# A change to a kernel

A Trainium2 kernel in raw Bass. Each change is traced through the code before it is run; then its result is given, and at the end why.

## The inputs

From the reference program:

~~~python
kernel_name = 'mk_flamingo_gated_d1_seqx_r4_f06d11'
~~~

The reference program's inputs, by name, type and shape:

~~~text
x: float32 [128, 128, 256]
ctx_768: float32 [128, 128, 192]
mask_BxS2_bf1: bool [128, 128]
g_xattn: float32 [1]
g_ffn: float32 [1]
L0_xattn_Wq: float32 [256, 256]
L0_xattn_Wk: float32 [192, 256]
L0_xattn_Wv: float32 [192, 256]
L0_xattn_Wo: float32 [256, 256]
L0_ffn_W1: float32 [1024, 256]
L0_ffn_b1: float32 [1024]
L0_ffn_W2: float32 [256, 1024]
L0_ffn_b2: float32 [256]
~~~

## The kernel

This version passes the check below. Parts that the changes do not touch are left out, as marked.

~~~python
from contextlib import ExitStack
import concourse.bass as bass
from concourse import mybir
F32 = mybir.dt.float32
F16 = mybir.dt.float16
BF16 = mybir.dt.bfloat16
I32 = mybir.dt.int32
U8 = mybir.dt.uint8
ACT = mybir.ActivationFunctionType
ALU = mybir.AluOpType
# ... lines 11 to 20 stand in the diff
    def after(self, k):
        s = self.parity + k
        return Group(self.half + s // 2, s % 2)
    @property
    def n(self):
        return self.half * 2 + self.parity
    def batch(self, b):
        return self.half * 4 + (2 * self.parity + b)
def bass_gated_cross_attention_ternary_ffn(
    nc: bass.Bass, x, ctx_in, mask, g_xattn, g_ffn, wq, wk, wv, wo, w1, b1, w2, b2, out
):
    B, S, D = x.shape
    C = ctx_in.shape[2]
    FF = w1.shape[0]
    P = 128
    HD = D // HEADS
    KD = D // P
    C1 = C - P
    T = 2 * S
    NG = B // 2
    UH = 4
    UNITS = HEADS // UH
    VC = 2 * HD + 1
    FB = FF // P
    QB = 4
# ... lines 46 to 51 left out
    HBUF = 4
# ... lines 53 to 56 left out
    with ExitStack() as top:
        def sem(name):
            return top.enter_context(nc.semaphore(name))
        def sb(name, shape, dt, where=top):
            return where.enter_context(nc.sbuf_tensor(name, shape, dt))
        xres = sb("xres", [P, B, D], F32)
        ident = sb("ident", [P, P], F32)
        ident16 = sb("ident16", [P, P], F16)
        ones = sb("ones", [P, P], F32)
        gates = sb("gates", [P, 4], F32)
        stats = sb("stats", [P, QB, 6], F32)
        meanvar = sb("meanvar", [P, QB, 2], F32)
# ... lines 69 to 76 stand in the diff
        wo_sb = sb("wo_sb", [P, KD, D], F32, one)
        maskT = sb("maskT", [P, B], F32, one)
        vmask = sb("vmask", [P, B], F32, one)
        escale = sb("escale", [P, B], F32, one)
        masks = [sb(f"masks{p}", [P, 4], F32, one) for p in range(2)]
        ctx_sb = [sb(f"ctx_sb{p}", [P, 2, C], F32, one) for p in range(2)]
        xln = sb("xln", [P, 2, D], F32, one)
        xlnT = sb("xlnT", [P, KD, T], F32, one)
        ctxT = sb("ctxT", [P, 2, T], F32, one)
        q16 = sb("q16", [P, 2, KD, T], F16, one)
        k16 = sb("k16", [P, 2, KD, T], F16, one)
# ... lines 88 to 95 stand in the diff
        rsum = sb("rsum", [P, 2, HEADS], F32, one)
        attn = [sb(f"attn{p}", [P, HEADS, HD], F32, one) for p in range(2)]
        attnT = sb("attnT", [P, KD, S], F32, one)
        one.close()
        two = ExitStack()
        w1T = sb("w1T", [P, KD, FF], F16, two)
# ... lines 102 to 111 left out
        yln = sb("yln", [P, QB, D], F32, two)
# ... lines 113 to 117 left out
        bank = [top.enter_context(nc.psum_tensor(f"bank{i}", [P, 512], F32)) for i in range(8)]
        tr_bank, pj_bank = bank[0], bank[1]
        sm_bank, st_bank, pv_bank = bank[2:4], bank[4:6], bank[6:8]
# ... lines 121 to 123 left out
        weights_in = sem("weights_in")
# ... lines 125 to 134 left out
        x_in = [sem(f"x_in{p}") for p in range(2)]
        ctx_loaded = [sem(f"ctx_loaded{p}") for p in range(2)]
        ln_step = sem("ln_step")
        ln_done = sem("ln_done")
        x_transposed, xT_copied = sem("x_transposed"), sem("xT_copied")
        ctx_transposed, ctxT_copied = sem("ctx_transposed"), sem("ctxT_copied")
        q_made, q_high, q_split = sem("q_made"), sem("q_high"), sem("q_split")
        k_made, k_high, k_split = sem("k_made"), sem("k_high"), sem("k_split")
        v_made, v_high, v_split = sem("v_made"), sem("v_high"), sem("v_split")
# ... lines 144 to 148 left out
        max_transposed, maxT_copied = sem("max_transposed"), sem("maxT_copied")
        max_moved = [sem(f"max_moved{b}") for b in range(2)]
        scored, exp_done, prob_split = sem("scored"), sem("exp_done"), sem("prob_split")
        weighed, sums_inverted, norm_read, norm_done = (
            sem("weighed"), sem("sums_inverted"), sem("norm_read"), sem("norm_done"))
        attn_transposed, attnT_copied = sem("attn_transposed"), sem("attnT_copied")
        projected, x1_done = sem("projected"), sem("x1_done")
# ... lines 156 to 159 left out
        y_step, y_done = sem("y_step"), sem("y_done")
        y_transposed, y_high, y_split = sem("y_transposed"), sem("y_high"), sem("y_split")
# ... lines 162 to 179 left out
        def load_x(sp, g):
            sp.dma_start(xres[:, bass.ds(g.batch(0), 2), :], x_v[:, bass.ds(g.batch(0), 2), :]).then_inc(
                x_in[g.parity], 16)
        def load_ctx(sp, g):
            sp.dma_start(ctx_sb[g.parity][:], ctx_v[:, bass.ds(g.batch(0), 2), :]).then_inc(
                ctx_loaded[g.parity], 16)
        def sp_group(sp, g, left):
            first = isinstance(g.half, int) and g.n == 0
# ... lines 188 to 193 left out
            if left >= 3:
                sp.wait_ge(ln_done, x_past)
                load_x(sp, g.after(3))
                sp.wait_ge(ctx_transposed, split)
                load_ctx(sp, g.after(3))
            if left >= 1:
                move_heads(sp, g.after(1), split, scores_before)
            move_max(sp, g, 1, max_b1)
# ... lines 202 to 218 stand in the diff
            for b in range(2):
# ... lines 220 to 226 stand in the diff
            for k in range(KD):
                last = pe.matmul(pj_bank[:, m * T:(m + 1) * T], wq_sb[:, k, m * P:(m + 1) * P],
                                 xlnT[:, k, :], start=(k == 0), stop=(k == KD - 1))
            if m == KD - 1:
                last.then_inc(q_made, 1)
        def project_k(pe, g, pj_free):
            pe.wait_ge(*pj_free)
            pe.wait_ge(ctxT_copied, g.n + 1)
            for m in range(KD):
                for k, rows in enumerate((P, C1)):
                    last = pe.matmul(pj_bank[:, m * T:(m + 1) * T], wk_sb[0:rows, k, m * P:(m + 1) * P],
                                     ctxT[0:rows, k, :], start=(k == 0), stop=(k == 1))
            last.then_inc(k_made, 1)
            return k_split, g.n + 1
        def project_v(pe, g, pj_free):
            pe.wait_ge(*pj_free)
            pe.wait_ge(ctxT_copied, g.n + 1)
            for b in range(2):
                for k, rows in enumerate((P, C1)):
                    last = pe.matmul(pj_bank[:, b * D:(b + 1) * D], ctxT[0:rows, k, b * S:(b + 1) * S],
                                     wv_sb[0:rows, k, :], start=(k == 0), stop=(k == 1))
            last.then_inc(v_made, 1)
            return v_split, g.n + 1
        def rough_scores(pe, g, b, u):
            n = g.batch(b) * UNITS + u
            if not (isinstance(n, int) and n < 2):
                pe.wait_ge(max_taken, n - 1)
            if b == 0 and u == 0:
                pe.wait_ge(k_moved[g.parity], 16 * 3 * (g.half + 1))
                pe.wait_ge(q_moved[g.parity], 16 * 3 * (g.half + 1))
            cols = slice(b * S, (b + 1) * S)
            for c in range(UH):
                last = pe.matmul(sm_bank[u % 2][:, c * S:(c + 1) * S],
                                 q_rows[g.parity][0:HD, u * UH + c, cols],
# ... lines 261 to 272 stand in the diff
                pe.wait_ge(max_moved[b], 16 * (g.n + 1))
            if not (isinstance(n, int) and n < 2):
                pe.wait_ge(exp_done, n - 1)
            cols = slice(b * S, (b + 1) * S)
            for c in range(UH):
                last = pe.matmul(st_bank[u % 2][:, c * S:(c + 1) * S],
                                 k_rows[g.parity][0:SR, u * UH + c, cols],
                                 q_rows[g.parity][0:SR, u * UH + c, cols], start=True, stop=True)
            last.then_inc(scored, 1)
        def weigh(pe, g, b, u):
            n = g.batch(b)
            half, c0 = u // 2, u % 2 * UH
            pe.wait_ge(prob_split, n * UNITS + (u + 1))
            if b == 0 and u == 0:
                pe.wait_ge(v_split, g.n + 1)
            if u % 2 == 0 and not (isinstance(n, int) and n == 0):
                pe.wait_ge(norm_read, n * 2 + (half - 1))
# ... lines 290 to 315 stand in the diff
            pe.transpose(st_bank[0][:, 0:B], maskT[:], ident[:]).then_inc(mask_transposed, 1)
            pe.wait_ge(mask_copied, 1)
# ... lines 318 to 324 stand in the diff
                project_q(pe, g0, m)
            tr = transpose_ctx(pe, g0, tr)
            pj = project_k(pe, g0, (q_split, 1))
            pj = project_v(pe, g0, pj)
            tr = transpose_ctx(pe, g1, tr)
            pj = project_k(pe, g1, pj)
            tr = transpose_x(pe, g1, tr)
            pe.wait_ge(*pj)
            for m in range(KD):
                project_q(pe, g1, m)
            for u in range(UNITS):
                rough_scores(pe, g0, 0, u)
            transpose_max(pe, g0, 0, tr)
# ... lines 338 to 393 stand in the diff
                act.wait_ge(q_made, g.n)
            act.copy(xlnT[:].rearrange("p k t -> p (k t)"), tr_bank[:]).then_inc(xT_copied, 1)
        def copy_ctxT(act, g):
            act.wait_ge(ctx_transposed, g.n + 1)
            if not (isinstance(g.half, int) and g.n == 0):
                act.wait_ge(v_made, g.n)
            act.copy(ctxT[:, 0, :], tr_bank[:, 0:T])
            act.copy(ctxT[0:C1, 1, :], tr_bank[0:C1, T:2 * T]).then_inc(ctxT_copied, 1)
        def high_q(act, g):
            act.wait_ge(q_made, g.n + 1)
            if not (isinstance(g.half, int) and g.n == 0):
                before = Group(g.half - 1, 1) if g.parity == 0 else Group(g.half, 0)
                act.wait_ge(q_moved[before.parity], 16 * 3 * (before.half + 1))
            act.copy(q16[:, 0].rearrange("p k t -> p (k t)"), pj_bank[:]).then_inc(q_high, 1)
        def high_k(act, g):
            act.wait_ge(k_made, g.n + 1)
            if not (isinstance(g.half, int) and g.n == 0):
                before = Group(g.half - 1, 1) if g.parity == 0 else Group(g.half, 0)
                act.wait_ge(k_moved[before.parity], 16 * 3 * (before.half + 1))
            act.copy(k16[:, 0].rearrange("p k t -> p (k t)"), pj_bank[:]).then_inc(k_high, 1)
        def high_v(act, g):
            act.wait_ge(v_made, g.n + 1)
            if not (isinstance(g.half, int) and g.n < 2):
                act.wait_ge(weighed, 2 * UNITS * (g.n - 1))
            act.wait_ge(masks_picked, g.n + 1)
            for b in range(2):
                last = act.activation(v16[g.parity][:, b, :, 0:HD],
                                      pj_bank[:, b * D:(b + 1) * D].rearrange("p (h d) -> p h d", h=HEADS),
                                      ACT.Identity, bias=0.0, scale=masks[g.parity][:, b:b + 1])
            last.then_inc(v_high, 1)
        def copy_maxT(act, g, b):
            n = g.batch(b)
            act.wait_ge(max_transposed, n + 1)
            if not (isinstance(g.half, int) and g.n == 0):
                act.wait_ge(max_moved[b], 16 * g.n)
            act.copy(smaxT[b][:],
                     tr_bank[0:2 * HEADS, 0:S // 2].bitcast(F16)).then_inc(maxT_copied, 1)
# ... lines 431 to 439 stand in the diff
            if not (isinstance(n, int) and n == 0):
                act.wait_ge(projected, n)
            act.copy(attnT[:].rearrange("p k t -> p (k t)"), tr_bank[:, 0:KD * S]).then_inc(attnT_copied, 1)
        def act_first(act):
            act.wait_ge(gates_in, 32)
            act.activation(gates[:, 2:4], gates[:, 0:2], ACT.Tanh).then_inc(gates_set, 1)
            g0, g1 = Group(0, 0), Group(0, 1)
# ... lines 447 to 451 left out
            copy_ctxT(act, g1)
            high_k(act, g1)
            copy_xT(act, g1)
            high_q(act, g1)
            copy_maxT(act, g0, 0)
# ... lines 457 to 534 stand in the diff
                              q16[:, 0].rearrange("p k t -> p (k t)"),
                              ALU.subtract).then_inc(q_split, 1)
        def low_k(dve, g):
            dve.wait_ge(k_high, g.n + 1)
            dve.tensor_tensor(k16[:, 1].rearrange("p k t -> p (k t)"), pj_bank[:],
                              k16[:, 0].rearrange("p k t -> p (k t)"),
                              ALU.subtract).then_inc(k_split, 1)
        def pick_masks(dve, g):
            if not (isinstance(g.half, int) and g.n < 2):
                dve.wait_ge(exp_done, 2 * UNITS * (g.n - 1))
            dve.tensor_scalar(masks[g.parity][:, 0:2], vmask[:, bass.ds(g.batch(0), 2)], 1.0, None, ALU.mult)
            dve.tensor_scalar(masks[g.parity][:, 2:4], escale[:, bass.ds(g.batch(0), 2)], 1.0, None,
                              ALU.mult).then_inc(masks_picked, 1)
        def low_v(dve, g):
            dve.wait_ge(v_high, g.n + 1)
            for b in range(2):
                dve.tensor_copy(v16[g.parity][:, b, :, 2 * HD:VC],
                                masks[g.parity][:, b:b + 1].unsqueeze(2).to_broadcast([P, HEADS, 1]))
                last = dve.scalar_tensor_tensor(
# ... lines 554 to 557 left out
        def take_max(dve, g, b, u):
            n = g.batch(b) * UNITS + u
            dve.wait_ge(rough_scored, n + 1)
            dve.tensor_reduce(smax[:, b, u * UH:(u + 1) * UH],
                              sm_bank[u % 2][:].rearrange("p (h j) -> p h j", h=UH), AX.X,
                              ALU.max).then_inc(max_taken, 1)
        def split_max(dve, g, b):
            n = g.batch(b)
            dve.wait_ge(max_taken, (n + 1) * UNITS)
            dve.tensor_scalar(smax16[:, b, 0:HEADS], smax[:, b, :], 1.0 / MAX_UNIT, None,
                              ALU.mult).then_inc(max_rounded, 1)
            dve.wait_ge(max_rounded, n + 1)
            dve.scalar_tensor_tensor(smax16[:, b, HEADS:2 * HEADS], smax[:, b, :], 1.0 / MAX_UNIT,
                                     smax16[:, b, 0:HEADS], ALU.mult, ALU.subtract).then_inc(max_split, 1)
        def normalise(dve, n, b, half):
            hb = HEADS // 2
            heads = slice(half * hb, (half + 1) * hb)
            dve.wait_ge(weighed, n * UNITS + 2 * (half + 1))
            if not (isinstance(n, int) and n < 2):
                dve.wait_ge(attn_transposed, n - 1)
            pv = pv_bank[half][:, 0:hb * VC].rearrange("p (h c) -> p h c", h=hb)
            dve.reciprocal(rsum[:, b, heads], pv[:, :, 2 * HD])
            dve.tensor_reduce(attn[b][:, heads, :],
                              pv[:, :, 0:2 * HD].rearrange("p h (two d) -> p h d two", two=2), AX.X,
                              ALU.add).then_inc(norm_read, 1)
            dve.wait_ge(norm_read, n * 2 + (half + 1))
            dve.tensor_tensor(attn[b][:, heads, :], attn[b][:, heads, :],
                              rsum[:, b, heads].unsqueeze(2).to_broadcast([P, hb, HD]),
                              ALU.mult).then_inc(norm_done, 1)
# ... lines 587 to 593 stand in the diff
            dve.memset(ones[:], 1.0).then_inc(consts_set, 1)
# ... lines 595 to 602 stand in the diff
                    rows = C1 if raw is wk_raw and k == 1 else P
                    for m in range(KD):
                        last = dve.tensor_copy(
                            w[0:rows, k, m * P:(m + 1) * P].rearrange("p (d j) -> p d j", d=HD),
                            raw[0:rows, k, :].rearrange("p (j m d) -> p m d j", m=KD, d=HD)[:, m])
                    last.then_inc(weights_permuted, 1)
            dve.wait_ge(mask_transposed, 1)
            dve.tensor_copy(vmask[:], st_bank[0][:, 0:B]).then_inc(mask_copied, 1)
            dve.wait_ge(mask_counted, 1)
            dve.tensor_scalar(maskT[:], st_bank[1][:, 0:B], 0.5, None, ALU.is_lt)
            dve.tensor_scalar(escale[:], st_bank[1][:, 0:B], 0.5, SCALE, ALU.is_gt, ALU.mult).then_inc(mask_f32, 1)
            dve.wait_ge(mask_f32, 2)
            dve.tensor_tensor(vmask[:], vmask[:], maskT[:], ALU.max).then_inc(mask_set, 1)
            dve.wait_ge(mask_set, 1)
            dve.wait_ge(gates_set, 1)
            pick_masks(dve, g0)
# ... lines 619 to 673 stand in the diff
                for u in range(UNITS):
                    low_prob(pool, g, b, u)
        def over_pairs(engine, do, pairs, apart=1):
            for s in range(2):
                do(engine, Group(0, s), 2 * pairs - 1 - s)
# ... lines 679 to 684 left out
        def over_groups(engine, do, apart=1):
            over_pairs(engine, do, NG // 2, apart)
# ... lines 687 to 709 left out
        def prepare_weights_pe(pe):
            pe.wait_ge(w_step, 2)
            pe.wait_ge(x1_done, B)
            pe.matmul(h_bank[0][:, 0:2], ones[:], wstat[:, 0:2], start=True, stop=True).then_inc(w_summed, 1)
            n = 0
            for i, (tern, rows, cols) in enumerate(((w1_t, FB, KD), (w2_t, KD, FB))):
                pe.wait_ge(w_ternary, i + 1)
                for c in range(cols):
                    for r in range(rows):
# ... lines 719 to 721 left out
                        last = pe.transpose(y_bank[0][q % 2][:].bitcast(F16)[:, o * P:(o + 1) * P],
                                            tern[:, r, c * P:(c + 1) * P], ident16[:])
                        n += 1
                        if o == 7:
                            last.then_inc(w_transposed, 1)
        def prepare_weights_act(act):
            flat = [w1T[:, k, :] for k in range(KD)] + [
                w2T[:, 4 * q:4 * q + 4, :].rearrange("p f d -> p (f d)") for q in range(FB // 4)]
# ... lines 730 to 750 stand in the diff
                if not (isinstance(g.half, int) and g.n == 0):
                    pe.wait_ge(y_split, KD * g.n)
                for b in range(QB):
                    last = pe.transpose(yt_bank[k][:, b * S:(b + 1) * S], yln[:, b, k * P:(k + 1) * P], ident[:])
                last.then_inc(y_transposed, 1)
        def high_y(act, g):
            for k in range(KD):
                act.wait_ge(y_transposed, KD * g.n + (k + 1))
# ... lines 759 to 761 left out
        def low_y(dve, g):
            for k in range(KD):
                dve.wait_ge(y_high, KD * g.n + (k + 1))
                dve.tensor_tensor(y16[g.parity][:, 1, k, :], yt_bank[k][:], y16[g.parity][:, 0, k, :],
                                  ALU.subtract).then_inc(y_split, 1)
        def hidden(pe, g, f):
            n = g.n * FB + f
            if f == 0:
                pe.wait_ge(y_split, KD * (g.n + 1))
# ... lines 771 to 773 left out
            for k in range(KD):
                for part in range(2):
                    last = pe.matmul(h_bank[f % 2][:], w1T[:, k, f * P:(f + 1) * P], y16[g.parity][:, part, k, :],
# ... lines 777 to 790 left out
        def second(pe, g, f):
# ... lines 792 to 795 left out
            for b in range(QB):
                o = y_bank[g.parity][b // 2][:, (b % 2) * D:(b % 2 + 1) * D]
                high = hid[f % HBUF][:].bitcast(BF16)[:, 2 * b * S + 1:2 * (b + 1) * S:2]
                pe.matmul(o, high, w2T[:, f, :], start=(f == 0 and b % 2 == 0), stop=False, skip_group_check=True)
                last = pe.matmul(o, hidl[f % HBUF][:, b * S:(b + 1) * S], w2T[:, f, :], start=False,
                                 stop=(f == FB - 1), skip_group_check=True)
            last.then_inc(h_used, 1)
        def pe_step(pe, g, left):
            first = isinstance(g.half, int) and g.n == 0
# ... lines 805 to 820 left out
        def add_y(dve, g):
# ... lines 822 to 825 left out
            for b in range(QB):
                o = y_bank[g.parity][b // 2][:, (b % 2) * D:(b % 2 + 1) * D]
                dve.scalar_tensor_tensor(ystage[g.parity][:, b, :], o, gate_f,
                                         xres[:, bass.ds(g.n * QB + b, 1), :].rearrange("p o d -> p (o d)"),
                                         ALU.mult, ALU.add).then_inc(y_added, 1)
        def dve_step(dve, g, left):
# ... lines 832 to 839 stand in the diff
                    low_y(dve, g.after(1))
            if left == 0:
                add_y(dve, g)
        def pool_step(pool, g, left):
            pool.wait_ge(y_done, QB * (g.n + 1))
            rows = xres[:, bass.ds(g.n * QB, QB), :]
            pool.tensor_tensor(rows, rows, b2g[:].unsqueeze(1).to_broadcast([P, QB, D]), ALU.add).then_inc(biased, 1)
        def sp_step(sp, g, left):
            sp.wait_ge(y_added, QB * (g.n + 1))
            sp.dma_start(out_v[:, bass.ds(g.n * QB, QB), :], ystage[g.parity][:]).then_inc(y_out[g.parity], 16)
        block = top.enter_context(nc.Block())
        @block.sync
        def _(sp):
            sp.dma_start(escale[:].bitcast(U8)[:, 0:S], mask).then_inc(mask_in, 16)
# ... lines 854 to 860 stand in the diff
            sp.dma_start(wv_sb[0:C1, 1, :], wv[P:C, :]).then_inc(weights_in, 16)
            sp.dma_start(wo_sb[:], wo.rearrange("(k p) n -> p k n", p=P)).then_inc(weights_in, 16)
            load_ctx(sp, Group(0, 1))
            sp.dma_start(gates[:, 0:1], g_xattn.partition_broadcast(P)).then_inc(gates_in, 16)
            sp.dma_start(gates[:, 1:2], g_ffn.partition_broadcast(P)).then_inc(gates_in, 16)
            sp.wait_ge(ln_done, 2)
# ... lines 867 to 873 left out
            sp.wait_ge(x1_done, B)
# ... lines 875 to 902 left out
        def _(act):
            act_first(act)
            over_groups(act, act_group)
            prepare_weights_act(act)
            high_y(act, Group(0, 0))
            steps(act, act_step)
# ... lines 909 to 919 stand in the diff
        "L0_xattn_Wo", "L0_ffn_W1", "L0_ffn_b1", "L0_ffn_W2", "L0_ffn_b2"]
_OUTS = [((128, 128, 256), "float32")]
def kernel(**inputs):
    import numpy as _np
# ... lines 924 to 928 left out
    for name in _INS:
        a = _np.ascontiguousarray(inputs[name])
        arrays[f"in_{name}_dram"] = a
        args.append(nc.dram_tensor(f"in_{name}_dram", a.shape, _mybir.dt.from_np(a.dtype), kind="ExternalInput").ap())
    for i, (shape, dtype) in enumerate(_OUTS):
        dt = _mybir.dt.from_np(_np.dtype(dtype))
        args.append(nc.dram_tensor(f"out_{i}_dram", shape, dt, kind="ExternalOutput").ap())
# ... lines 936 to 939 left out
~~~

## The check

Each version is built for the chip and then run in the instruction-level simulator with its race detector on. The run must end, and the outputs must be finite and agree with the reference within bounds. A version can fail by a data race, a semaphore race, a deadlock, NaN or inf, wrong values, a read of memory that it has not written, or a refusal by the build. The simulator fills memory that was never written with NaN and refuses most reads of bytes that still belong to an earlier tile. The race detector takes semaphore waits and drains, with what follows from them, as order. Queue order serves between TensorE's matmuls and transposes, except in the row-tile case below; on another engine it does not order a compute instruction's write after an earlier compute instruction's read, whatever the distance. It also counts as data races, when nothing orders them, two engines on one PSUM bank and 32-partition quadrant, reads included; two matmuls from different row tiles of one tiling mode into one bank and quadrant; and two Pool instructions in which different Q7 cores both read or both write the same 16 partitions, the cores being counted from each operand's start partition. A wait on an engine's compute instruction covers its earlier compute instructions. Most reads of SBUF or PSUM bytes last written under another tensor's name are refused, padding included.

## Change 1, to the kernel above

~~~diff
--- before.py
+++ after.py
@@ -11,10 +11,10 @@
 AX = mybir.AxisListType
 HEADS = 16
 EPS = 1e-5
-LN_PARTS = 4
 NEWTON = 3
+LN_B = 7
 RSQRT_SEED = float(0x5F3759DF)
-LN_STEPS = 4 + 3 * NEWTON
+LN_PARTS = 5 + 3 * NEWTON
 class Group:
     def __init__(self, half, parity):
         self.half, self.parity = half, parity
@@ -69,8 +69,6 @@
         rstd = sb("rstd", [P, 3, QB], F32)
         gate_x, gate_f = gates[:, 2:3], gates[:, 3:4]
         one = ExitStack()
-        wq_raw = sb("wq_raw", [P, KD, D], F32, one)
-        wk_raw = sb("wk_raw", [P, 2, D], F32, one)
         wq_sb = sb("wq_sb", [P, KD, D], F32, one)
         wk_sb = sb("wk_sb", [P, 2, D], F32, one)
         wv_sb = sb("wv_sb", [P, 2, D], F32, one)
@@ -88,8 +86,10 @@
         q_rows = [sb(f"q_rows{p}", [SR, HEADS, T], F16, one) for p in range(2)]
         k_rows = [sb(f"k_rows{p}", [64, HEADS, T], F16, one) for p in range(2)]
         v16 = [sb(f"v16_{p}", [P, 2, HEADS, VC], F16, one) for p in range(2)]
-        prob = [sb(f"prob{p}", [P, UH * S], F32, one) for p in range(2)]
-        probl = [sb(f"probl{p}", [P, UH * S], F16, one) for p in range(2)]
+        prob = [sb(f"prob{p}", [P, UH * S], F32, one) for p in range(UNITS)]
+        probl = [sb(f"probl{p}", [P, UH * S], F16, one) for p in range(UNITS)]
+        wq_raw = prob[0][:].rearrange("p (k n) -> p k n", k=KD)
+        wk_raw = prob[1][:].rearrange("p (k n) -> p k n", k=2)
         smax = sb("smax", [P, 2, HEADS], F32, one)
         smax16 = sb("smax16", [P, 2, 2 * HEADS], F16, one)
         smaxT = [sb(f"smaxT{p}", [2 * HEADS, S], F16, one) for p in range(2)]
@@ -202,17 +202,18 @@
             if left >= 1:
                 move_max(sp, g.after(1), 0, max_b0)
         def transpose_x(pe, g, tr_free):
-            pe.wait_ge(*tr_free)
+            for busy in tr_free:
+                pe.wait_ge(*busy)
             pe.wait_ge(ln_done, 2 * (g.n + 1))
             for k in range(KD):
                 for b in range(2):
                     last = pe.transpose(tr_bank[:, k * T + b * S:k * T + (b + 1) * S],
                                         xln[:, b, k * P:(k + 1) * P], ident[:])
             last.then_inc(x_transposed, 1)
-            return xT_copied, g.n + 1
+            return [(xT_copied, g.n + 1)]
         def transpose_ctx(pe, g, tr_free):
-            if tr_free:
-                pe.wait_ge(*tr_free)
+            for busy in tr_free:
+                pe.wait_ge(*busy)
             pe.wait_ge(ctx_loaded[g.parity], 16 * (g.half + 1))
             for b in range(2):
                 pe.transpose(tr_bank[:, b * S:(b + 1) * S], ctx_sb[g.parity][:, b, 0:P], ident[:])
@@ -220,7 +221,7 @@
                 last = pe.transpose(tr_bank[0:C1, T + b * S:T + (b + 1) * S],
                                     ctx_sb[g.parity][:, b, P:C], ident[:])
             last.then_inc(ctx_transposed, 1)
-            return ctxT_copied, g.n + 1
+            return [(ctxT_copied, g.n + 1)]
         def project_q(pe, g, m):
             if m == 0:
                 pe.wait_ge(xT_copied, g.n + 1)
@@ -261,12 +262,13 @@
                                  k_rows[g.parity][0:HD, u * UH + c, cols], start=True, stop=True)
             last.then_inc(rough_scored, 1)
         def transpose_max(pe, g, b, tr_free):
-            pe.wait_ge(*tr_free)
+            for busy in tr_free:
+                pe.wait_ge(*busy)
             n = g.batch(b)
             pe.wait_ge(max_split, n + 1)
             pe.transpose(tr_bank[0:2 * HEADS, 0:S // 2].bitcast(F16), smax16[:, b, :],
                          ident16[:]).then_inc(max_transposed, 1)
-            return maxT_copied, n + 1
+            return [(maxT_copied, n + 1)]
         def scores(pe, g, b, u):
             n = g.batch(b) * UNITS + u
             if u == 0:
@@ -290,26 +292,28 @@
             for c in range(UH):
                 o = pv_bank[half][:, (c0 + c) * VC:(c0 + c + 1) * VC]
                 v = v16[g.parity][:, b, u * UH + c, :]
-                high = prob[u % 2][:].bitcast(BF16)[:, 2 * c * S + 1:2 * (c + 1) * S:2]
+                high = prob[u][:].bitcast(BF16)[:, 2 * c * S + 1:2 * (c + 1) * S:2]
                 pe.matmul(o, high, v, start=True, stop=False)
-                last = pe.matmul(o, probl[u % 2][:, c * S:(c + 1) * S], v, start=False, stop=True)
+                last = pe.matmul(o, probl[u][:, c * S:(c + 1) * S], v, start=False, stop=True)
             last.then_inc(weighed, 1)
         def transpose_attn(pe, n, b, tr_free):
-            pe.wait_ge(*tr_free)
+            for busy in tr_free:
+                pe.wait_ge(*busy)
             pe.wait_ge(norm_done, 2 * n + 2)
             for k in range(KD):
                 last = pe.transpose(tr_bank[:, k * S:(k + 1) * S],
                                     attn[b][:].rearrange("p h d -> p (h d)")[:, k * P:(k + 1) * P], ident[:])
             last.then_inc(attn_transposed, 1)
-            return attnT_copied, n + 1
-        def project_out(pe, n, pj_free):
-            pe.wait_ge(*pj_free)
+            return [(attnT_copied, n + 1)]
+        def project_out(pe, n, tr_free):
+            for busy in tr_free:
+                pe.wait_ge(*busy)
             pe.wait_ge(attnT_copied, n + 1)
             for k in range(KD):
-                last = pe.matmul(pj_bank[:, 0:D], attnT[:, k, :], wo_sb[:, k, :], start=(k == 0),
+                last = pe.matmul(tr_bank[:, 0:D], attnT[:, k, :], wo_sb[:, k, :], start=(k == 0),
                                  stop=(k == KD - 1))
             last.then_inc(projected, 1)
-            return x1_done, n + 1
+            return [(x1_done, n + 1)]
         def pe_first(pe):
             pe.wait_ge(consts_set, NC_SETS)
             pe.wait_ge(mask_f32, 1)
@@ -318,7 +322,7 @@
             pe.matmul(st_bank[1][:, 0:B], ones[:], vmask[:], start=True, stop=True).then_inc(mask_counted, 1)
             g0, g1 = Group(0, 0), Group(0, 1)
             pe.wait_ge(ln_done, 2)
-            tr = transpose_x(pe, g0, (ln_done, 2))
+            tr = transpose_x(pe, g0, [])
             pe.wait_ge(weights_in, 16 * 6)
             pe.wait_ge(weights_permuted, 4)
             for m in range(KD):
@@ -338,56 +342,63 @@
         def pe_group(pe, g, left):
             first = isinstance(g.half, int) and g.n == 0
             g1, g2 = g.after(1), g.after(2)
-            tr = (maxT_copied, g.batch(0) + 1)
-            pj = (q_split, g.n + 2) if left >= 1 else (x1_done, g.batch(0) - 1)
-            for u in range(UNITS):
-                if u == 0:
-                    rough_scores(pe, g, 1, 0)
-                    rough_scores(pe, g, 1, 1)
-                elif u < UNITS - 1:
-                    rough_scores(pe, g, 1, u + 1)
-                scores(pe, g, 0, u)
-                if u == 0 and left >= 1:
-                    pj = project_v(pe, g1, pj)
-                if u == 1 and not first:
-                    tr = transpose_attn(pe, g.batch(0) - 1, 1, tr)
-                if u == UNITS - 1:
-                    tr = transpose_max(pe, g, 1, tr)
-                if u:
-                    weigh(pe, g, 0, u - 1)
-                if u == 2 and not first:
-                    pj = project_out(pe, g.batch(0) - 1, pj)
-                if u == 2 and left >= 2:
-                    tr = transpose_ctx(pe, g2, tr)
+            before = g.after(-1)
+            tr = [(maxT_copied, 1)] if first else [(x1_done, g.batch(0) - 1)]
+            rough_scores(pe, g, 1, 0)
+            rough_scores(pe, g, 1, 1)
+            scores(pe, g, 0, 0)
+            if not first:
+                weigh(pe, before, 1, 2)
             if left >= 2:
-                pj = project_k(pe, g2, pj)
-            weigh(pe, g, 0, UNITS - 1)
-            for u in range(UNITS):
-                if u == 0:
-                    if left >= 1:
-                        rough_scores(pe, g1, 0, 0)
-                        rough_scores(pe, g1, 0, 1)
-                elif u < UNITS - 1 and left >= 1:
-                    rough_scores(pe, g1, 0, u + 1)
-                scores(pe, g, 1, u)
-                if u == 0 and left >= 2:
-                    tr = transpose_x(pe, g2, tr)
-                if u == 1:
-                    tr = transpose_attn(pe, g.batch(0), 0, tr)
-                if u == UNITS - 1 and left >= 1:
-                    transpose_max(pe, g1, 0, tr)
-                if u:
-                    weigh(pe, g, 1, u - 1)
-                if u == 2:
-                    pj = project_out(pe, g.batch(0), pj)
+                tr = transpose_ctx(pe, g2, tr)
+            rough_scores(pe, g, 1, 2)
+            scores(pe, g, 0, 1)
+            if not first:
+                weigh(pe, before, 1, 3)
+            if left >= 1:
+                project_v(pe, g1, (q_split, g.n + 2))
+            rough_scores(pe, g, 1, 3)
+            scores(pe, g, 0, 2)
+            weigh(pe, g, 0, 0)
+            if not first:
+                tr = transpose_attn(pe, g.batch(0) - 1, 1, tr)
+            scores(pe, g, 0, 3)
+            weigh(pe, g, 0, 1)
+            tr = transpose_max(pe, g, 1, tr)
             if left >= 2:
-                pe.wait_ge(*pj)
+                project_k(pe, g2, (v_split, g.n + 2))
+            if not first:
+                tr = project_out(pe, g.batch(0) - 1, tr)
+            if left >= 1:
+                rough_scores(pe, g1, 0, 0)
+                rough_scores(pe, g1, 0, 1)
+            scores(pe, g, 1, 0)
+            weigh(pe, g, 0, 2)
+            if left >= 2:
+                tr = transpose_x(pe, g2, tr)
+            if left >= 1:
+                rough_scores(pe, g1, 0, 2)
+            scores(pe, g, 1, 1)
+            weigh(pe, g, 0, 3)
+            if left >= 1:
+                rough_scores(pe, g1, 0, 3)
+            scores(pe, g, 1, 2)
+            weigh(pe, g, 1, 0)
+            tr = transpose_attn(pe, g.batch(0), 0, tr)
+            scores(pe, g, 1, 3)
+            weigh(pe, g, 1, 1)
+            if left >= 1:
+                tr = transpose_max(pe, g1, 0, tr)
+            if left >= 2:
+                pe.wait_ge(k_split, g.n + 3)
                 for m in range(KD):
                     project_q(pe, g2, m)
-            weigh(pe, g, 1, UNITS - 1)
+            tr = project_out(pe, g.batch(0), tr)
             if left == 0:
+                for u in range(2, UNITS):
+                    weigh(pe, g, 1, u)
                 tr = transpose_attn(pe, g.batch(1), 1, tr)
-                project_out(pe, g.batch(1), pj)
+                project_out(pe, g.batch(1), tr)
         def copy_xT(act, g):
             act.wait_ge(x_transposed, g.n + 1)
             if not (isinstance(g.half, int) and g.n == 0):
@@ -431,9 +442,9 @@
         def exponentials(act, g, b, u):
             n = g.batch(b) * UNITS + u
             act.wait_ge(scored, n + 1)
-            if not (isinstance(n, int) and n < 2):
-                act.wait_ge(weighed, n - 1)
-            act.activation(prob[u % 2][:], st_bank[u % 2][:], ACT.Exp, bias=0.0,
+            if not (isinstance(n, int) and n < UNITS):
+                act.wait_ge(weighed, n - (UNITS - 1))
+            act.activation(prob[u][:], st_bank[u % 2][:], ACT.Exp, bias=0.0,
                            scale=masks[g.parity][:, 2 + b:3 + b]).then_inc(exp_done, 1)
         def copy_attnT(act, n):
             act.wait_ge(attn_transposed, n + 1)
@@ -457,78 +468,71 @@
         def act_group(act, g, left):
             first = isinstance(g.half, int) and g.n == 0
             g1, g2 = g.after(1), g.after(2)
-            for u in range(UNITS):
-                exponentials(act, g, 0, u)
-                if u == 1 and not first:
-                    copy_attnT(act, g.batch(0) - 1)
-                if u == 0 and left >= 1:
-                    high_v(act, g1)
-                if u == 2 and left >= 2:
-                    copy_ctxT(act, g2)
+            exponentials(act, g, 0, 0)
+            if left >= 2:
+                copy_ctxT(act, g2)
+            exponentials(act, g, 0, 1)
+            if left >= 1:
+                high_v(act, g1)
+            exponentials(act, g, 0, 2)
+            if not first:
+                copy_attnT(act, g.batch(0) - 1)
+            exponentials(act, g, 0, 3)
             copy_maxT(act, g, 1)
             if left >= 2:
                 high_k(act, g2)
-            for u in range(UNITS):
-                exponentials(act, g, 1, u)
-                if u == 1:
-                    copy_attnT(act, g.batch(0))
-                if u == 0 and left >= 2:
-                    copy_xT(act, g2)
+            exponentials(act, g, 1, 0)
+            if left >= 2:
+                copy_xT(act, g2)
+            exponentials(act, g, 1, 1)
+            exponentials(act, g, 1, 2)
+            copy_attnT(act, g.batch(0))
+            exponentials(act, g, 1, 3)
             if left >= 1:
                 copy_maxT(act, g1, 0)
             if left >= 2:
                 high_q(act, g2)
             if left == 0:
                 copy_attnT(act, g.batch(1))
-        def ln_statistics(dve, rows, step, base):
+        def ln_part(dve, i, rows, outs, step, base, done):
             n = len(rows)
-            for i, r in enumerate(rows):
-                last = dve.bn_stats(stats[:, i, :], r)
+            half, y, t = rstd[:, 0, 0:n], rstd[:, 1, 0:n], rstd[:, 2, 0:n]
+            if i > 0:
+                dve.wait_ge(step, base + i)
+            if i == 0:
+                for b, row in enumerate(rows):
+                    last = dve.bn_stats(stats[:, b, :], row)
+            elif i == 1:
+                dve.tensor_copy(t, stats[:, 0:n, 1])
+                for b in range(n):
+                    last = dve.bn_aggr(meanvar[:, b, :], stats[:, b, :])
+            elif i == 2:
+                last = dve.tensor_scalar(t, meanvar[:, 0:n, 1], EPS, None, ALU.add)
+            elif i == 3:
+                dve.tensor_scalar(y.bitcast(I32), t.bitcast(I32), -0.5, RSQRT_SEED, ALU.mult, ALU.add)
+                last = dve.tensor_scalar(half, t, -0.5, None, ALU.mult)
+            elif i < LN_PARTS - 1:
+                if i % 3 == 1:
+                    last = dve.tensor_tensor(t, y, y, ALU.mult)
+                elif i % 3 == 2:
+                    last = dve.tensor_tensor(t, t, half, ALU.mult)
+                else:
+                    last = dve.scalar_tensor_tensor(y, t, 1.5, y, ALU.add, ALU.mult)
+            else:
+                for b, (row, o) in enumerate(zip(rows, outs)):
+                    dve.tensor_scalar(o, row, meanvar[:, b, 0:1], rstd[:, 1, b:b + 1], ALU.subtract,
+                                      ALU.mult).then_inc(done, 1)
+                return
             last.then_inc(step, 1)
-            dve.wait_ge(step, base + 1)
-            dve.tensor_copy(rstd[:, 2, 0:n], stats[:, 0:n, 1])
-            for i in range(n):
-                last = dve.bn_aggr(meanvar[:, i, :], stats[:, i, :])
-            last.then_inc(step, 1)
-        def ln_seed(dve, n, step, base):
-            half, y, t = rstd[:, 0, 0:n], rstd[:, 1, 0:n], rstd[:, 2, 0:n]
-            dve.wait_ge(step, base + 2)
-            dve.tensor_scalar(t, meanvar[:, 0:n, 1], EPS, None, ALU.add).then_inc(step, 1)
-            dve.wait_ge(step, base + 3)
-            dve.tensor_scalar(y.bitcast(I32), t.bitcast(I32), -0.5, RSQRT_SEED, ALU.mult,
-                              ALU.add)
-            dve.tensor_scalar(half, t, -0.5, None, ALU.mult).then_inc(step, 1)
-        def ln_newton(dve, n, step, base, k):
-            half, y, t = rstd[:, 0, 0:n], rstd[:, 1, 0:n], rstd[:, 2, 0:n]
-            at = base + 4 + 3 * k
-            dve.wait_ge(step, at)
-            dve.tensor_tensor(t, y, y, ALU.mult).then_inc(step, 1)
-            dve.wait_ge(step, at + 1)
-            dve.tensor_tensor(t, t, half, ALU.mult).then_inc(step, 1)
-            dve.wait_ge(step, at + 2)
-            dve.scalar_tensor_tensor(y, t, 1.5, y, ALU.add, ALU.mult).then_inc(step, 1)
-        def ln_apply(dve, rows, outs, step, base, done):
-            dve.wait_ge(step, base + LN_STEPS)
-            for i, (r, o) in enumerate(zip(rows, outs)):
-                dve.tensor_scalar(o, r, meanvar[:, i, 0:1], rstd[:, 1, i:i + 1], ALU.subtract,
-                                  ALU.mult).then_inc(done, 1)
-        def x_rows(g):
-            return [xres[:, bass.ds(g.batch(b), 1), :].rearrange("p o d -> p (o d)") for b in range(2)]
-        def norm_x(dve, g, part):
-            base = g.n * LN_STEPS
-            if part == 0:
-                dve.wait_ge(x_in[g.parity], 16 * (g.half + 1))
-                ln_statistics(dve, x_rows(g), ln_step, base)
-            if part == 1:
-                ln_seed(dve, 2, ln_step, base)
-                ln_newton(dve, 2, ln_step, base, 0)
-            if part == 2:
-                for k in range(1, NEWTON):
-                    ln_newton(dve, 2, ln_step, base, k)
-            if part == 3:
-                if not (isinstance(g.half, int) and g.n == 0):
+        def norm_x(dve, g, parts):
+            for i in parts:
+                if i == 0:
+                    dve.wait_ge(x_in[g.parity], 16 * (g.half + 1))
+                if i == LN_PARTS - 1 and not (isinstance(g.half, int) and g.n == 0):
                     dve.wait_ge(x_transposed, g.n)
-                ln_apply(dve, x_rows(g), [xln[:, b, :] for b in range(2)], ln_step, base, ln_done)
+                rows = [xres[:, bass.ds(g.batch(b), 1), :].rearrange("p o d -> p (o d)")
+                        for b in range(2)] if i in (0, LN_PARTS - 1) else (None, None)
+                ln_part(dve, i, rows, [xln[:, b, :] for b in range(2)], ln_step, g.n * (LN_PARTS - 1), ln_done)
         def low_q(dve, g):
             dve.wait_ge(q_high, g.n + 1)
             dve.tensor_tensor(q16[:, 1].rearrange("p k t -> p (k t)"), pj_bank[:],
@@ -587,7 +591,7 @@
         def add_attention(dve, n):
             dve.wait_ge(projected, n + 1)
             row = xres[:, bass.ds(n, 1), :].rearrange("p o d -> p (o d)")
-            dve.scalar_tensor_tensor(row, pj_bank[:, 0:D], gate_x, row, ALU.mult, ALU.add).then_inc(x1_done, 1)
+            dve.scalar_tensor_tensor(row, tr_bank[:, 0:D], gate_x, row, ALU.mult, ALU.add).then_inc(x1_done, 1)
         def dve_first(dve):
             for p in range(2):
                 dve.memset(k_rows[p][32:64].rearrange("p h t -> p (h t)"), -MAX_UNIT).then_inc(consts_set, 1)
@@ -595,8 +599,7 @@
             dve.wait_ge(mask_in, 16)
             dve.tensor_copy(maskT[:], escale[:].bitcast(U8)[:, 0:B]).then_inc(mask_f32, 1)
             g0, g1 = Group(0, 0), Group(0, 1)
-            for part in range(LN_PARTS):
-                norm_x(dve, g0, part)
+            norm_x(dve, g0, range(LN_PARTS))
             dve.wait_ge(weights_in, 16 * 6)
             for raw, w in ((wq_raw, wq_sb), (wk_raw, wk_sb)):
                 for k in range(2):
@@ -619,55 +622,71 @@
             low_q(dve, g0)
             low_k(dve, g0)
             low_v(dve, g0)
-            for part in range(LN_PARTS):
-                norm_x(dve, g1, part)
+            norm_x(dve, g1, range(LN_PARTS))
             low_k(dve, g1)
             low_q(dve, g1)
             for u in range(UNITS):
                 take_max(dve, g0, 0, u)
             split_max(dve, g0, 0)
+            norm_x(dve, g0.after(2), range(0, LN_B))
         def dve_group(dve, g, left):
             first = isinstance(g.half, int) and g.n == 0
-            g1, g2 = g.after(1), g.after(2)
+            g1, g2, g3 = g.after(1), g.after(2), g.after(3)
+            def norm(i):
+                if i < LN_B and left >= 3:
+                    norm_x(dve, g3, (i,))
+                if i >= LN_B and left >= 2:
+                    norm_x(dve, g2, (i,))
             if left >= 1:
                 pick_masks(dve, g1)
+            take_max(dve, g, 1, 0)
+            norm(7)
+            norm(8)
+            take_max(dve, g, 1, 1)
+            norm(9)
             if not first:
                 normalise(dve, g.batch(0) - 1, 1, 1)
-            take_max(dve, g, 1, 0)
-            take_max(dve, g, 1, 1)
+            norm(10)
+            take_max(dve, g, 1, 2)
+            norm(11)
             if left >= 1:
                 low_v(dve, g1)
-            if left >= 2:
-                norm_x(dve, g2, 0)
-            take_max(dve, g, 1, 2)
-            if left >= 2:
-                norm_x(dve, g2, 1)
+            norm(12)
             take_max(dve, g, 1, 3)
             split_max(dve, g, 1)
+            norm(13)
+            normalise(dve, g.batch(0), 0, 0)
+            if left >= 2:
+                low_k(dve, g2)
+            norm(0)
             if not first:
                 add_attention(dve, g.batch(0) - 1)
-            normalise(dve, g.batch(0), 0, 0)
-            if left >= 2:
-                norm_x(dve, g2, 2)
-                norm_x(dve, g2, 3)
-                low_k(dve, g2)
+            if left >= 1:
+                take_max(dve, g1, 0, 0)
+            norm(1)
+            if left >= 1:
+                take_max(dve, g1, 0, 1)
+            norm(2)
             normalise(dve, g.batch(0), 0, 1)
-            if left >= 1:
-                for u in range(UNITS):
-                    take_max(dve, g1, 0, u)
-            if left >= 1:
+            norm(3)
+            if left >= 1:
+                take_max(dve, g1, 0, 2)
+                norm(4)
+                take_max(dve, g1, 0, 3)
                 split_max(dve, g1, 0)
-            add_attention(dve, g.batch(0))
+            norm(5)
             normalise(dve, g.batch(1), 1, 0)
+            norm(6)
             if left >= 2:
                 low_q(dve, g2)
+            add_attention(dve, g.batch(0))
             if left == 0:
                 normalise(dve, g.batch(1), 1, 1)
                 add_attention(dve, g.batch(1))
         def low_prob(pool, g, b, u):
             n = g.batch(b) * UNITS + u
             pool.wait_ge(exp_done, n + 1)
-            pool.tensor_tensor(probl[u % 2][:], prob[u % 2][:], prob[u % 2][:].bitcast(BF16)[:, 1::2],
+            pool.tensor_tensor(probl[u][:], prob[u][:], prob[u][:].bitcast(BF16)[:, 1::2],
                                ALU.subtract).then_inc(prob_split, 1)
         def pool_group(pool, g, left):
             for b in range(2):
@@ -730,21 +749,13 @@
             for q, dst in enumerate(flat):
                 act.wait_ge(w_transposed, q + 1)
                 act.copy(dst, y_bank[0][q % 2][:].bitcast(F16)).then_inc(wT_copied, 1)
-        def norm_y(dve, g, part):
-            base = g.n * LN_STEPS
-            rows = [xres[:, bass.ds(g.n * QB + b, 1), :].rearrange("p o d -> p (o d)") for b in range(QB)]
-            if part == 0:
-                ln_statistics(dve, rows, y_step, base)
-            if part == 1:
-                ln_seed(dve, QB, y_step, base)
-                ln_newton(dve, QB, y_step, base, 0)
-            if part == 2:
-                for k in range(1, NEWTON):
-                    ln_newton(dve, QB, y_step, base, k)
-            if part == 3:
-                if not (isinstance(g.half, int) and g.n == 0):
-                    dve.wait_ge(y_transposed, 2 * g.n)
-                ln_apply(dve, rows, [yln[:, b, :] for b in range(QB)], y_step, base, y_done)
+        def norm_y(dve, g, parts):
+            for i in parts:
+                if i == LN_PARTS - 1 and not (isinstance(g.half, int) and g.n == 0):
+                    dve.wait_ge(y_transposed, KD * g.n)
+                rows = [xres[:, bass.ds(g.n * QB + b, 1), :].rearrange("p o d -> p (o d)")
+                        for b in range(QB)] if i in (0, LN_PARTS - 1) else (None,) * QB
+                ln_part(dve, i, rows, [yln[:, b, :] for b in range(QB)], y_step, g.n * (LN_PARTS - 1), y_done)
         def transpose_y(pe, g):
             pe.wait_ge(y_done, QB * (g.n + 1))
             for k in range(KD):
@@ -832,8 +843,9 @@
             first = isinstance(g.half, int) and g.n == 0
             for f in range(FB):
                 low_h(dve, g, f)
-                if f < LN_PARTS and left >= 1:
-                    norm_y(dve, g.after(1), f)
+                if f < 4 and left >= 1:
+                    norm_y(dve, g.after(1), (range(0, 2), range(2, 8), range(8, LN_PARTS - 1),
+                                             range(LN_PARTS - 1, LN_PARTS))[f])
                 if f == LAG and not first:
                     add_y(dve, Group(g.half - 1, 1) if g.parity == 0 else Group(g.half, 0))
                 if f == FB // 2 + 1 and left >= 1:
@@ -854,7 +866,7 @@
             load_x(sp, Group(0, 0))
             load_ctx(sp, Group(0, 0))
             load_x(sp, Group(0, 1))
-            sp.dma_start(wq_raw[:], wq.rearrange("(k p) n -> p k n", p=P)).then_inc(weights_in, 16)
+            sp.dma_start(wq_raw, wq.rearrange("(k p) n -> p k n", p=P)).then_inc(weights_in, 16)
             sp.dma_start(wk_raw[:, 0, :], wk[0:P, :]).then_inc(weights_in, 16)
             sp.dma_start(wk_raw[0:C1, 1, :], wk[P:C, :]).then_inc(weights_in, 16)
             sp.dma_start(wv_sb[:, 0, :], wv[0:P, :]).then_inc(weights_in, 16)
@@ -909,11 +921,10 @@
         @block.vector
         def _(dve):
             dve_first(dve)
-            over_groups(dve, dve_group)
+            over_groups(dve, dve_group, 2)
             dve.wait_ge(x1_done, B)
             prepare_weights_dve(dve)
-            for part in range(LN_PARTS):
-                norm_y(dve, Group(0, 0), part)
+            norm_y(dve, Group(0, 0), range(LN_PARTS))
             low_y(dve, Group(0, 0))
             steps(dve, dve_step)
 _INS = ["x", "ctx_768", "mask_BxS2_bf1", "g_xattn", "g_ffn", "L0_xattn_Wq", "L0_xattn_Wk", "L0_xattn_Wv",
~~~

### Trace

1. The hunks, in order.
 - Constants: `LN_PARTS = 5 + 3 * NEWTON` = 14, `LN_B = 7`; `LN_STEPS` (13) goes.
 - Allocation: `wq_raw`, `wk_raw` become views of `prob[0]`, `prob[1]`; `prob` and `probl` go from 2 to 4 buffers.
 - Transposes: `tr_free` becomes a list of waits.
 - `weigh`: `prob[u]`, `probl[u]`. `project_out` moves from `pj_bank` to `tr_bank`.
 - `pe_group`: reordered, with units 2 and 3 of batch 1 weighed in the next group.
 - `exponentials`: waits `weighed, n - (UNITS - 1)`. `act_group`: reordered.
 - Layer norm: cut into parts. `dve_group`: parts 0–6 of g3 and 7–13 of g2.
 - `add_attention` reads `tr_bank`; `low_prob` uses `[u]`; `norm_y` is re-cut; the DMA of wq goes into the view; `over_groups(dve, dve_group, 2)`.

2. Sizes: S=128, D=256, B=128, KD=2, UNITS=4, HD=16, NG=64. The new part count: parts 0 to 12 each increment once, so 13 per group, equal to `g.n * (LN_PARTS - 1)`. Newton parts 4..12 by `i % 3` give t=y·y (4, 7, 10), t·half (5, 8, 11) and y (6, 9, 12); part 13 applies. The arithmetic equals the old one.

3. Space. In bytes per partition, with C at its most, 256:
 - top: xres 131072, ident 512, ident16 256, ones 512, gates 16, stats 96, meanvar 32, rstd 48 = 132544.
 - one: four weights 8192, three mask tiles 1536, masks 32, ctx_sb 4096, xln/xlnT/ctxT 6144, q16/k16 4096, q_rows and k_rows 32768, v16 4224, prob 8192, probl 4096, smax/smax16/smaxT 768, rsum 128, attn 2048, attnT 1024 = 77344.
 - Sum 209888, against about 208 KiB usable by the Trainium skill's SBUF page. Rounding small tiles to 32 bytes adds 64. It fits.

4. Do the views `wq_raw` and `wk_raw` lose data or a name? Each view is 2·256 = 512 floats, exactly a `prob` buffer, and carries the tensor's own name. The rows of `wk_raw` past C1 are not read (`rows = C1 if raw is wk_raw and k == 1`). The first `Exp` into `prob[0]` waits `scored`; PE waited `weights_permuted, 4` long before, which follows all four DVE copy sets. The overwrite is ordered.

5. `prob` reuse. Unit n writes `prob[u]`, last read by unit n−4; `weighed >= n-3` means n−4 is weighed. That matmul waited `prob_split`, so Pool's read of it is covered too. Pool's write of `probl[u]` follows `exp_done`, hence the same wait. For n=4 the threshold is 1, right; for n<4 nothing is needed.

6. Order of `weighed`. PE issues b0 u0..3, b1 u0, u1, then in the next group `weigh(pe, before, 1, 2)` and 3. The counts stay consecutive. `g.after(-1)` for parity 0 gives `Group(half-1, 1)`, right. With left 0, the loop `range(2, UNITS)` finishes the last batch, so none is dropped or doubled.

7. `pv_bank` reuse. u=0 of batch n waits `norm_read, 2n-1`, half 0 of n−1; u=2 waits 2n, half 1 of n−1. Deferred b1 u2 needs `normalise(batch(0),0,1)`, which DVE issues in the earlier group; b0 u2 of g needs `normalise(batch(0)-1,1,1)`, issued after `norm(9)` in the same group, and that waits only for `weigh(before,1,3)`, already ahead on PE. No overlap on a bank.

8. Chain on `tr_bank`. At a non-first start it is `x1_done, batch(0)-1`: the previous group's `project_out` was for batch(0)−2, so the count matches. Then ctx → `ctxT_copied`, attn → `attnT_copied`, max → `maxT_copied`, `project_out` → `x1_done`, x → `xT_copied`, attn → `attnT_copied`, max → `maxT_copied`, `project_out`. Every write waits for the previous reader, ACT or DVE, so no two engines meet on the bank. In the first group the start is `maxT_copied, 1`, from `transpose_max(pe, g0, 0, tr)`. With left < 2 or 0 the skipped links leave `tr` at the last real use.

9. Chain on `pj_bank`: q of g1 (`q_split, g.n+2`) → v of g1 (`v_split, g.n+2`) → k of g2 (`k_split, g.n+3`) → q of g2. The removed projection leaves no gap.

10. Could ACT lock up now that `copy_ctxT(g2)` precedes `high_v(g1)`? It waits `v_made >= g.n+2`, which is `project_v(g1)`. PE reaches that after `scores(0,1)` and `weigh(before,1,3)`, needing only earlier exps and DVE's `take_max(g,1,0)`. `project_v` itself needs `low_q(g1)` of the previous DVE group. No cycle. The wait also protects `ctxT` from being overwritten before `project_v` reads it.

11. Middle trip, DVE against PE. `rough_scores(g,1,2)` needs max (1,0), issued first; (1,3) needs (1,1), issued ahead of the blocking `normalise`. `low_v(g1)` needs `high_v` after exp (0,1). `normalise(batch(0),0,0)` needs weigh (0,1), ahead of `project_k`; `low_k(g2)` needs `project_k`, which waits only `low_v` and the chain. `rough_scores(g1,0,2)` needs `take_max(g1,0,0)`, and (0,3) needs (0,1); both precede `normalise(0,1)`, which waits for `weigh(g,0,3)`. `transpose_attn(batch(0))` then follows. `project_q` precedes `project_out` on PE as `low_q` precedes `add_attention` on DVE. The exps (1,2) and (1,3) need weighs (0,2) and (0,3), both issued before them. Each wait is met.

12. The shared `stats`, `meanvar`, `rstd` across groups are the subtle part: g3's part 1 overwrites `meanvar` and t after g2's part 13 read `meanvar` and y. DVE queue order would not order that. Part 1 waits `step, base + 1`, the increment of g3's part 0, issued after g2's part 13, so the wait covers it. The `stats` write of part 0 follows g2's part 2 wait on part 1. Part 3's write of y lies behind the same waits. `xln` still waits `x_transposed, g.n`.

13. Is x for g3 there when part 0 runs in group g? `load_x(sp, g.after(3))` sits at the head of the matching SP group, after a move of maxima that this group's scores need anyway. The value `x_past` and the prologue load of group 2 are in lines left out. A threshold of either g1's or g2's `ln_done` is met before `norm(0)`, since `norm(13)` precedes it. Part 0 of each group now waits `x_in` no later than before, so the sharing of that semaphore is not loosened.

14. Tail. With left=2, parts 7–13 of g2 run on parts 0–6 done at left=3; at left<3 no g3 is started. `over_groups(..., 2)` peels further for the `left >= 3` test; its loop is left out. `norm_y` covers (0,2), (2,8), (8,13), (13,14): all 14, and waits `y_transposed, KD * g.n`, the old value.

15. `add_attention` takes one PSUM input and one SBUF input on VectorE, legal. The next phase starts behind `x1_done, B`, after every `tr_bank` read.

16. No fault found. The riskiest new access is g3's write of `meanvar` behind g2's apply, closed by `dve.wait_ge(step, base + i)`; next is the chain on `tr_bank`, closed by `return [(x1_done, n + 1)]`. What remains open is only the hidden SP lines. The forecast is a pass.

Verdict before the run: it passes the check (chance of passing: 87 in 100).

### Result

The version passed the check.

## Why change 1 passed

A near version failed with a data race:

~~~text
PsumBankConflict: PSUM bank conflict (core 0): Activation READ(bank0) and the earlier PE WRITE(bank0) both use PSUM bank 0, partitions 0-31, and nothing orders them: the earlier instruction is PE instruction #189 and engine Activation is only synchronized with PE instructions through #187.
Prior Instruction I-772 :  PE Matmult out=[dt.float32@bank0_set+256:[[512, 128], [1, 256]]] in=[dt.float32@wo_sb_set+256:[[512, 128], [1, 256]], dt.float32@attnT_set+128:[[256, 128], [1, 128]]] start_tensor_calc=False stop_tensor_calc=True tile_size=(128, 128) tile_position=(0, 0)  update:S[projected]++1
[cut]
~~~

From that version to this one (the hunks that bear on the fault; 6 others are left out):

~~~diff
--- before.py
+++ after.py
@@ -306,8 +306,10 @@
             last.then_inc(attn_transposed, 1)
             return [(attnT_copied, n + 1)]
-        def project_out(pe, n):
+        def project_out(pe, n, tr_free):
+            for busy in tr_free:
+                pe.wait_ge(*busy)
             pe.wait_ge(attnT_copied, n + 1)
             for k in range(KD):
-                last = pe.matmul(tr_bank[:, D:2 * D], attnT[:, k, :], wo_sb[:, k, :], start=(k == 0),
+                last = pe.matmul(tr_bank[:, 0:D], attnT[:, k, :], wo_sb[:, k, :], start=(k == 0),
                                  stop=(k == KD - 1))
             last.then_inc(projected, 1)
@@ -366,8 +366,8 @@
             weigh(pe, g, 0, 1)
             tr = transpose_max(pe, g, 1, tr)
-            if not first:
-                tr = tr + project_out(pe, g.batch(0) - 1)
             if left >= 2:
                 project_k(pe, g2, (v_split, g.n + 2))
+            if not first:
+                tr = project_out(pe, g.batch(0) - 1, tr)
             if left >= 1:
                 rough_scores(pe, g1, 0, 0)
@@ -389,15 +389,15 @@
             weigh(pe, g, 1, 1)
             if left >= 1:
-                transpose_max(pe, g1, 0, tr)
-            tr = project_out(pe, g.batch(0))
+                tr = transpose_max(pe, g1, 0, tr)
             if left >= 2:
                 pe.wait_ge(k_split, g.n + 3)
                 for m in range(KD):
                     project_q(pe, g2, m)
+            tr = project_out(pe, g.batch(0), tr)
             if left == 0:
                 for u in range(2, UNITS):
                     weigh(pe, g, 1, u)
-                transpose_attn(pe, g.batch(1), 1, tr)
-                project_out(pe, g.batch(1))
+                tr = transpose_attn(pe, g.batch(1), 1, tr)
+                project_out(pe, g.batch(1), tr)
         def copy_xT(act, g):
             act.wait_ge(x_transposed, g.n + 1)
~~~

The likeliest break was bank 0. `project_out` now writes `tr_bank`, where ACT reads every transposed tile, and a semaphore must separate the two even at disjoint columns. The rule stands in the message ("PSUM bank conflict") and in the Trainium skill's PSUM page, which guards by bank and quadrant, not by address.

What keeps it right is `for busy in tr_free: pe.wait_ge(*busy)` in `project_out`, fed by `tr = transpose_max(pe, g1, 0, tr)`, which yields `(maxT_copied, n + 1)`. PE waits until `copy_maxT` has read the bank. An `x1_done` wait then holds the next writer until `add_attention` has read it: `return [(x1_done, n + 1)]` within a group, and `[(x1_done, g.batch(0) - 1)]` at the head of the next group, where the returned list is not carried over.

The near version had `project_out(pe, n)` with no such wait, and it discarded the result of `transpose_max(pe, g1, 0, tr)`. Its message names the k = 1 matmul of `project_out` (`wo_sb_set+256`, `attnT_set+128`) as #189, with ACT synchronized only through #187. Counting printed PE transposes and matmuls, waits excluded, gives 55 in `pe_first`, then 132 in the first group up to that `transpose_max`: 187. So the ACT reader is very likely `copy_maxT` of g1; the message does not name it. The near version wrote columns `D:2 * D`, so disjoint columns gave no protection.

On a chip. No chip run of this version is shown, and a pass in the simulator leaves that open.

The trace in hindsight. The forecast was right. Step 8 decided it: it follows the chain of `tr_bank` writes through a group, each to the wait for its previous reader, ACT included.

Step 10 is false in "needing only earlier exps and DVE's take_max(g,1,0)". That PE path also passes `transpose_ctx`, which waits on `x1_done` (from the second group on) and `ctx_loaded`, and `weigh`, which waits on `prob_split` and `norm_read`. All come from earlier work or loads, so no cycle follows.

Step 7 is false in "that waits only for `weigh(before,1,3)`": from the third group on, that `normalise` also waits `attn_transposed, n - 1`. PE issued that transpose in the previous group, so the conclusion stands.

Step 16 credits `return [(x1_done, n + 1)]` for the chain. That guards only DVE's read; the near version's run points to the wait inside `project_out`.

Step 13 on `x_past` and the load of group 2, and step 14's "peels further", rested on left-out lines. The pass settles both for the simulator.

To carry over. When a matmul output moves into a PSUM bank that another engine reads, check both that its writer waits for the bank's last reader and that the next writer waits for its own reader; separate columns do not help.
